# A change to a kernel

A Trainium2 kernel in raw Bass. Each change is traced through the code before it is run; then its result is given, and at the end why.

## The inputs

From the reference program:

~~~python
kernel_name = 'mk_cond_resid_d4_seqx_r4_e3e60c'
~~~

The reference program's inputs, by name, type and shape:

~~~text
x: float32 [8, 256, 1024]
itok_B_0_4: int32 [8]
condB_codebook: float32 [8]
itok_B_0_2: int32 [8]
itok_B_0_7: int32 [8]
L0_cond_weight: float32 [1024, 1024]
L0_cond_lora_A: float32 [5, 1024, 32]
L0_cond_lora_B_w: float32 [1024, 32]
L1_cond_weight: float32 [1024, 1024]
L1_cond_scale_log: float32 [1024, 8, 1]
L1_cond_lora_A: float32 [64, 1024]
L1_cond_lora_B: float32 [1024, 64]
L2_cond_W: float32 [1024, 1024]
L2_cond_lora_A: float32 [5, 1024, 32]
L2_cond_lora_B_w: float32 [1024, 32]
L3_cond_W: float32 [1024, 1024]
L3_cond_Wr: float32 [8, 1024]
L3_cond_A: float32 [8, 16, 1024]
L3_cond_B: float32 [8, 1024, 16]
~~~

## The kernel

This version passes the check below. Parts that the changes do not touch are left out, as marked.

~~~python
from contextlib import ExitStack
from math import factorial
import concourse.bass as bass
from concourse import mybir
ALU = mybir.AluOpType
ACT = mybir.ActivationFunctionType
AX = mybir.AxisListType
F32 = mybir.dt.float32
F32R = mybir.dt.float32r
I32 = mybir.dt.int32
U32 = mybir.dt.uint32
P = 128
LOG2E = 1.4426950408889634
LN2_HIGH = 0.693359375
LN2_LOW = -2.12194440054690583e-4
ROUND = 1.5 * (1 << 23)
EXP_TERMS = 8
EXP_LOW, EXP_HIGH = -87.0, 88.0
BANK = 512
class Chain:
    def __init__(self, eng, sem):
        self.eng, self.sem, self.n = eng, sem, 0
    def __call__(self, instruction):
        instruction.then_inc(self.sem, 1)
        self.n = self.n + 1
        self.eng.wait_ge(self.sem, self.n)
def build(nc, x, lab0, codebook, lab2, lab7, W0, A0, B0, W1, scale_log, A1, B1, W2, A2, B2, W3, Wr, A3, B3, out):
    BATCH, SEQ, D = x.shape
    LABELS, _, R = A0.shape
    R1 = A1.shape[0]
    E, RE, _ = A3.shape
    ER = E * RE
    KT = D // P
    G1 = scale_log.shape[1]
    LEVELS = codebook.shape[0]
    TILES = BATCH * SEQ // P
    PER_BATCH = SEQ // P
    C_H, C_LOGIT, C_LOW2 = D, D + ER, D + ER + E
    C_ALL = C_LOW2 + LABELS * R
    NR = ER + E
    assert (D, PER_BATCH, D // G1, ER, KT, LEVELS, R1, R) == (1024, 2, P, P, 8, 8, 64, 32)
    C_A = D + R
    PASSES = 3 * KT + 2
    B2_PASS, U_PASS = KT - 1, 3 * KT + 1
    HALF = KT // 2
    OFF = 2 * R
    SEL = (0, OFF + C_LOW2)
    W_TILE = C_LOW2 + 2 * R
    PART = W_TILE // 3
    Q = 32
    QUARTERS = P // Q
    SEL_PITCH = OFF + C_LOW2 + 2 * R
    def thirds(width):
        part = -(-width // 6) * 2
        return [(n * part, min(width, (n + 1) * part)) for n in range(3)]
    def pass_of(t):
        return t if t < B2_PASS else t + 1
    def splits(t):
        return t + 1 if t <= 2 * KT else t + 2
    with ExitStack() as ctx:
        def sb(name, shape, dt=F32):
            return ctx.enter_context(nc.sbuf_tensor(name, shape, dt))
        def sem(name):
            return ctx.enter_context(nc.semaphore(name))
        ident = sb("ident", [P, P])
        bp = sb("bp", [2 * R, C_ALL])
        bs = sb("bs", [P, KT, 2 * R], F32R)
        scale, rscale = sb("scale", [P, KT, G1]), sb("rscale", [P, KT, G1])
        exp_t, exp_n = sb("exp_t", [P, 2, KT, G1]), sb("exp_n", [P, KT, G1], I32)
        book = sb("book", [P, LEVELS])
        steps = sb("steps", [P, LEVELS])
        thr = sb("thr", [P, LEVELS])
        tmp8 = sb("tmp8", [P, 2 * LEVELS])
        labi = sb("labi", [1, 2 * BATCH], I32)
        labf = sb("labf", [1, 4 * BATCH])
        labu = sb("labu", [1, 2 * BATCH], I32)
        lab7i = sb("lab7i", [P, BATCH], I32)
        lab7f = sb("lab7f", [P, BATCH])
        iota_i = sb("iota_i", [P, E], I32)
        iota_f = sb("iota_f", [P, E])
        bias7 = sb("bias7", [P, BATCH, E])
        def place(name, at, shape, dt=F32):
            with ExitStack() as spot:
                if at:
                    spot.enter_context(nc.sbuf_tensor(f"{name}_at", [P, at // 4], F32))
                return spot.enter_context(nc.sbuf_tensor(name, shape, dt))
        T_LO = 42240
        hg_hi, hg_lo = place("hg_hi", 0, [P, KT, C_LOW2], F32R), place("hg_lo", T_LO, [P, KT, C_LOW2], F32R)
        w0_raw = place("w0_raw", T_LO, [P, KT, C_LOW2])
        hc_hi, hc_lo = place("hc_hi", 0, [P, KT, C_ALL], F32R), place("hc_lo", T_LO, [P, KT, C_ALL], F32R)
        h_hi, h_lo = place("h_hi", 0, [P, KT, SEL_PITCH], F32R), place("h_lo", T_LO, [P, KT, SEL_PITCH], F32R)
        q = place("q", 37120, [P, KT, P])
        ldelta = [place("ldelta0", T_LO + 37120, [P, D]), place("ldelta1", 196608, [P, D])]
        g = place("g", 84480, [P, KT, C_LOW2])
        cres = place("cres", 84480, [P, KT, C_ALL])
        a_hi, a_lo = place("a_hi", 121600, [P, D], F32R), place("a_lo", 125696, [P, D], F32R)
        bst = place("bst", 129792, [P, D], F32R)
        qtmp = place("qtmp", 133888, [P, KT, P])
        w_hi, w_lo = place("w_hi", 137984, [P, 2, KT, P], F32R), place("w_lo", 146176, [P, 2, KT, P], F32R)
        w_st = place("w_st", 154368, [P, 2, KT, P])
        a2_raw = place("a2_raw", 154368, [P, KT, LABELS * R])
        a_t = place("a_t", 162816, [P, KT, C_A])
        a0_raw = place("a0_raw", 154368, [P, KT, LABELS * R])
        low_hi = place("low_hi", 154368, [P, KT, LABELS * R], F32R)
        tsel_h, tsel_l = place("tsel_h", 159488, [P, 2, P], F32R), place("tsel_l", 160512, [P, 2, P], F32R)
        a0_hi = place("a0_hi", 126720, [P, KT, LABELS * R], F32R)
        a0_lo = place("a0_lo", 131840, [P, KT, LABELS * R], F32R)
        low_lo = place("low_lo", 162816, [P, KT, LABELS * R], F32R)
        x_st = place("x_st", 167936, [P, 2, D])
        xt = place("xt", 176128, [P, KT, P])[:]
        xt_hi, xt_lo = place("xt_hi", 180224, [P, 2, KT, P], F32R), place("xt_lo", 188416, [P, 2, KT, P], F32R)
        b3_raw = place("b3_raw", 196608, [P, KT, E, RE])
        b3_hi, b3_lo = place("b3_hi", 137984, [P, D], F32R), place("b3_lo", 146176, [P, D], F32R)
        vb_hi, vb_lo = place("vb_hi", 92672, [P, C_LOW2], F32R), place("vb_lo", 97312, [P, C_LOW2], F32R)
# ... lines 115 to 121 left out
        top_i = place("top_i", 114880, [P, 8], U32)
        def row(n, rows=slice(0, P), width=D):
            return a_t[rows, n, 0:width]
        a3_st, wr_st, b1_st, b2_st, a1_st = row(6), row(7, slice(0, E)), row(5), row(4, width=KT * R), row(3)
        b1_dup = b1_st.rearrange("p (k u r) -> p k u r", k=KT, u=2)
        b2_raw = b2_st.rearrange("p (k r) -> p k r", k=KT)
        acc = ctx.enter_context(nc.psum_tensor("acc", [P, 2, 3 * BANK], F32))
        aux = ctx.enter_context(nc.psum_tensor("aux", [P, 2 * BANK], F32))
        def in_banks(slot, h, c0, c1):
            lead = (OFF, 0)[h]
            for bank in range(3):
                a, b = max(c0, bank * PART - lead), min(c1, (bank + 1) * PART - lead)
                if a < b:
                    at = bank * BANK + a + lead - bank * PART
                    yield acc[:, slot, at:at + b - a], a, b
        def in_bank(slot, h, c0, c1):
            (where, _, _), = in_banks(slot, h, c0, c1)
            return where
        def v_columns(slot):
            return acc[:, slot, 0:2 * R] if slot == 0 else in_bank(slot, 1, C_LOW2, W_TILE)
        w3_in = [sem(f"w3_in{k}") for k in range(KT)]
        small_in, tables_in, a3_in, a2_in = sem("small_in"), sem("tables_in"), sem("a3_in"), sem("a2_in")
# ... lines 144 to 163 left out
        w_split = sem("w_split")
# ... lines 165 to 170 left out
        ld_ready = sem("ld_ready")
        ld_eye = sem("ld_eye")
        v_ready = sem("v_ready")
        n_ready = sem("n_ready")
        w1e_done = sem("w1e_done")
# ... lines 176 to 197 left out
        GLINKS = 10
        WARM, BRIDGE = 14, 16
        SELS = 4
        x_rows = x.rearrange("b s d -> (b s) d")
        out_rows = out.rearrange("b s d -> (b s) d")
        def slices(w):
            return w.rearrange("(k p) i -> p k i", p=P)
        WRITTEN = (tuple(range(KT)), tuple(range(KT)), tuple(reversed(range(KT))), tuple(range(KT)))
        def table_count(stage, k):
            return KT * stage + WRITTEN[stage].index(k) + 1
        def read_order(p):
            if p == 2 * KT:
                return tuple(reversed(range(KT)))
            if p == 2 * KT + 1:
                return tuple(reversed(range(KT - 1))) + (KT - 1,)
            return tuple(range(KT))
        def wait_used(eng, p, k):
            at = read_order(p).index(k)
            if at < KT - 1:
                eng.wait_ge(h_used, (KT - 1) * p + at + 1)
            else:
                eng.wait_ge(acc_done, p + 1)
        def a_block(m, ks=slice(0, KT)):
            return a_t[:, ks, 0:D].rearrange("p k (a f) -> p k a f", a=QUARTERS)[:, :, :, bass.ds(m * Q, Q)]
        def quartered(w):
            return w.rearrange("p k (a q) -> p k a q", a=QUARTERS)
        def tile_schedule(eng, tile):
            tile(0, 0, 0, False, True)
            tile(1, 0, 1, True, True)
            with eng.Fori(1, BATCH - 1) as b:
                for h in range(2):
                    tile(b * 2 + h, b, h, True, True)
            tile(TILES - 2, BATCH - 1, 0, True, True)
            tile(TILES - 1, BATCH - 1, 1, True, False)
            tile(TILES, BATCH, 0, True, None)
        a3_tiles = [(k, min(KT, k + 3)) for k in range(0, KT, 3)]
        def w3_at(k):
            return acc[:, 1, 0:D] if k % 2 else aux[:, :]
        def a3_at(bank, k0, k1):
            return acc[:, min(bank, 1), 2 * BANK:2 * BANK + (k1 - k0) * NR].rearrange("p (k c) -> p k c", k=k1 - k0)
        block = ctx.enter_context(nc.Block())
        @block.sync
        def _(sp):
            for h in range(2):
                sp.sem_inc(out_done[h], 32)
            def load_w2(t):
                if t >= 2:
                    sp.wait_ge(w_split, splits(t - 2))
                sp.dma_start(w_st[:, t % 2], slices(W2)[:, :, t * P:(t + 1) * P]).then_inc(w_in[t % 2], 16)
            def load_w1(n):
                sp.dma_start(row(n), W1[n * P:(n + 1) * P, :]).then_inc(w1_in[n], 16)
            for k in range(KT):
                sp.dma_start(g[:, :, k * P:(k + 1) * P], slices(W3)[:, :, k * P:(k + 1) * P]).then_inc(w3_in[k], 16)
# ... lines 251 to 257 left out
            for u in range(2):
                sp.dma_start(b1_dup[:, :, u], B1.rearrange("(k p) r -> p k r", p=P)).then_inc(lora_in, 16)
                sp.dma_start(row(3, slice(u * R1, (u + 1) * R1)), A1).then_inc(lora_in, 16)
            load_w1(0)
            load_w1(1)
# ... lines 263 to 281 left out
            load_w1(7)
            sp.wait_ge(w_split, splits(KT - 1))
            for l in range(LABELS):
                sp.dma_start(a2_raw[:, :, l * R:(l + 1) * R], A2[l].rearrange("(k p) r -> p k r", p=P)).then_inc(a2_in, 16)
            for k in range(KT):
                wait_used(sp, KT, k)
                sp.dma_start(w0_raw[:, k, 0:D], W0[k * P:(k + 1) * P, :]).then_inc(w0_in[k], 16)
                sp.dma_start(w0_raw[:, k, D:C_A], B0[k * P:(k + 1) * P, :]).then_inc(w0_in[k], 16)
            sp.wait_ge(w1e_done, KT)
            for e in range(E):
                sp.dma_start(b3_raw[:, :, e], B3[e].rearrange("(k p) r -> p k r", p=P)).then_inc(b3_in, 16)
            sp.wait_ge(a2_done, KT)
            for l in range(LABELS):
                for a in range(QUARTERS):
                    sp.dma_start(a0_raw[a * Q:(a + 1) * Q, :, l * R:(l + 1) * R],
                                 A0[l].rearrange("(a k q) r -> a q k r", a=QUARTERS, q=Q)[a]).then_inc(a0_in, 16)
            sp.wait_ge(w_split, splits(3 * KT - 1))
            sp.wait_ge(u_done, 1)
            def load_x(h, row):
                for a in range(QUARTERS):
                    f0 = a * (D // QUARTERS)
                    sp.dma_start(x_st[a * Q:(a + 1) * Q, h].rearrange("r (c f) -> r c f", c=QUARTERS),
                                 x_rows[bass.ds(row, P), f0:f0 + D // QUARTERS].rearrange("(c r) f -> r c f", r=Q)
                                 ).then_inc(x_in[h], 16)
            for t in range(2):
                load_x(t, t * P)
            BANK_2 = [list(in_banks(h, h, 0, D))[2][1] for h in range(2)]
            def tile_io(t, h, load, store):
                if load:
                    sp.wait_ge(x_tr, t * 2 + 2)
                    load_x(h, t * P + 2 * P)
                if store:
                    for bank in range(2):
                        sp.wait_ge(o_act[bank], t + 1)
                    c = BANK_2[h]
                    sp.dma_start(out_rows[bass.ds(t * P, P), 0:c], out_sb[:, h, 0:c]).then_inc(out_done[h], 16)
                    sp.wait_ge(o_dve, t + 1)
                    sp.dma_start(out_rows[bass.ds(t * P, P), c:D], out_sb[:, h, c:D]).then_inc(out_done[h], 16)
# ... lines 320 to 326 left out
            for t in range(TILES - 4, TILES):
                tile_io(t, t % 2, False, True)
            for h in range(2):
                sp.wait_ge(out_done[h], 32 * (TILES // 2 + 1))
        @block.gpsimd
        def _(pool):
            def add_eye(tile, m):
                return pool.tensor_tensor(tile[:, m, :], tile[:, m, :], ident[:], ALU.add)
            pool.memset(ident[:], 0.0).then_inc(made, 1)
            pool.wait_ge(made, 1)
            pool.affine_select(out=ident[:], in_=ident[:], compare_op=ALU.not_equal, fill=1.0, base=0,
                               pattern=[[-1, P]], channel_multiplier=1).then_inc(made, 1)
            pool.iota(iota_i[:], pattern=[[1, E]], base=0, channel_multiplier=0).then_inc(made, 1)
            pool.wait_ge(made, 3)
            pool.memset(a_lo[R1:2 * R1].bitcast(F32), 0.0).then_inc(a1_zero, 1)
            pool.wait_ge(a1_zero, 1)
            def eye_w2(t):
                pool.wait_ge(w_in[t % 2], 16 * (t // 2 + 1))
                add_eye(w_st[:, t % 2], t).then_inc(w_eye, 1)
            def eye_delta(n):
                pool.wait_ge(v_ready, n + 1)
                at = ldelta[n % 2][:, n * P:(n + 1) * P]
                pool.tensor_tensor(at, at, ident[:], ALU.add).then_inc(ld_eye, 1)
            def eye_w0(k):
                pool.wait_ge(w0_in[k], 32)
                at = w0_raw[:, k, k * P:(k + 1) * P]
                pool.tensor_tensor(at, at, ident[:], ALU.add).then_inc(w0_eye, 1)
            for k in range(KT):
                pool.wait_ge(w3_in[k], 16)
                add_eye(g[:, :, k * P:(k + 1) * P], k).then_inc(w3_eye, 1)
                if k == 0:
                    eye_w2(0)
            eye_w2(1)
            for n in range(4):
                eye_w2(n + 2)
                eye_delta(n)
            eye_w2(6)
            eye_w2(7)
            eye_delta(4)
            for k in range(KT):
                eye_w0(k)
            for n in (5, 6, 7):
                eye_delta(n)
            def label(which, b):
                return pool.value_load(labu[0:1, bass.ds(b + which * BATCH, 1)], min_val=0, max_val=LABELS - 1)
            def select(h, c, label_, parts):
                for dst, src in zip((h_hi, h_lo), parts):
                    pool.tensor_copy(dst[:, :, SEL[h] + c:SEL[h] + c + R],
                                     src[:, :, bass.ds(label_ * R, R)]).then_inc(sel_ready, 1)
            def select_both(h, l0, l2):
                select(h, 0, l0, (a0_hi, a0_lo))
                select(h, R, l2, (low_hi, low_lo))
            def twice(ap, rows):
                return ap.unsqueeze(1).to_broadcast([rows, 2, ap.shape[-1]])
            def mixer(l2, h):
                for ts, c, rows in ((tsel_h, c_hi, P), (tsel_l, c_lo, 2 * R)):
                    pool.tensor_copy(ts[0:rows, h].rearrange("p (u c) -> p u c", u=2)[:, :, R:2 * R],
                                     twice(c[0:rows, bass.ds(l2 * R, R)], rows)).then_inc(tsel_ready, 1)
            pool.wait_ge(w_split, splits(KT - 1))
            for n, ts in enumerate((tsel_h, tsel_l)):
                pool.memset(ts[:].bitcast(F32), 0.0).then_inc(zeroed, 1)
            pool.wait_ge(zeroed, 2)
            for n, (h, rows) in enumerate(((0, slice(0, 2 * R)), (1, slice(0, 2 * R)), (0, slice(2 * R, P)),
                                           (1, slice(2 * R, P)))):
                pool.tensor_copy(tsel_h[rows, h].rearrange("p (u c) -> p u c", u=2),
                                 twice(ident[rows, rows], 2 * R)).then_inc(eyed, 1)
                pool.wait_ge(eyed, n + 1)
            pool.wait_ge(tables, 2)
            first_l0, first_l2 = label(0, 0), label(1, 0)
            pool.wait_ge(a0_done, 1)
            pool.wait_ge(acc_done, PASSES)
            select(0, 0, first_l0, (a0_hi, a0_lo))
            pool.wait_ge(low_done, 1)
            select(0, R, first_l2, (low_hi, low_lo))
            pool.wait_ge(h_ready, 4 * KT)
            select_both(1, first_l0, first_l2)
            pool.wait_ge(vb_done, 5)
            for h in range(2):
                mixer(first_l2, h)
            with pool.Fori(1, BATCH) as b:
# ... lines 407 to 415 left out
        def _(act):
            act.sem_inc(acc_free, 2)
            def w_high(t, src, dst=None):
                dst = w_hi[:, t % 2] if dst is None else dst
                act.copy(dst, src).then_inc(w_hi_done, 1)
            def w2_high(t):
                act.wait_ge(w_eye, t + 1)
                w_high(t, w_st[:, t % 2])
            for k in range(KT):
                act.wait_ge(w3_t, k + 1)
                act.copy(hg_hi[:, k, 0:D], w3_at(k)).then_inc(split_hi, 1)
                if k == 0:
                    w2_high(0)
                if k in (0, 1):
                    act.wait_ge(a3_t, k + 1)
                    for bank in ((0, 1), (2,))[k]:
                        k0, k1 = a3_tiles[bank]
                        act.copy(hg_hi[:, k0:k1, C_H:C_LOW2], a3_at(bank, k0, k1)).then_inc(a3_hd, 1)
            w2_high(1)
            act.wait_ge(lora_in, 64)
            act.copy(a_hi[:], a1_st).then_inc(a1_hd, 1)
            act.wait_ge(b1_t, 1)
            act.mul(bst[:], aux[:, :], 0.5).then_inc(b1_hd, 1)
            act.wait_ge(small_in, 64)
            act.mul(bs[:, :, 0:R], b2_raw, 0.5).then_inc(b2_hd, 1)
            def copy_delta(n):
                act.wait_ge(ld_done, n + 1)
                if n >= 2:
                    act.wait_ge(w1e_done, n - 1)
                act.copy(ldelta[n % 2][:], aux[:, :]).then_inc(ld_ready, 1)
            def normalise(n):
                act.wait_ge(v_ready, n + 1)
                act.wait_ge(tables, 1)
                for gr in range(G1):
                    at = a_t[:, n, gr * P:(gr + 1) * P]
                    act.activation(at, at, ACT.Copy, scale=rscale[:, n, gr:gr + 1]).then_inc(n_ready, 1)
            def evacuate(dst, slot, row0, rows, width):
                parts = thirds(width)
                part = parts[0][1]
                banks = acc[row0:row0 + rows, slot, :].rearrange("p (n c) -> p n c", n=3)
                even = 3 if width == 3 * part else 2
                last = act.copy(dst[:, 0:even * part].rearrange("p (n c) -> p n c", n=even), banks[:, 0:even, 0:part])
                if even == 2:
                    last.then_inc(acc_part, 1)
                    last = act.copy(dst[:, 2 * part:width], banks[:, 2, 0:width - 2 * part])
                last.then_inc(acc_free, 1)
            def w2_step(t):
                act.wait_ge(acc_done, pass_of(t - 2) + 1)
                w2_high(t)
            def w1_high(n):
                act.wait_ge(w1_t, n + 1)
                act.wait_ge(acc_done, pass_of(KT + n - 2) + 1)
                w_high(n, aux[:, :].rearrange("p (k o) -> p k o", k=KT))
            def out_g(m):
                p = pass_of(m)
                act.wait_ge(acc_done, p + 1)
                evacuate(g[:, m, :], p % 2, 0, P, C_LOW2)
            def out_a(n):
                p = pass_of(KT + n)
                act.wait_ge(acc_done, p + 1)
                evacuate(a_t[:, n, :], p % 2, 0, P, C_A)
            def w0_high(k):
                act.wait_ge(w0_eye, k + 1)
                wait_used(act, KT, k)
                act.copy(hg_hi[:, k, 0:C_A], w0_raw[:, k, 0:C_A]).then_inc(split_hi, 1)
            copy_delta(0)
            w2_step(2)
            out_g(0)
            normalise(0)
            copy_delta(1)
            w2_step(3)
            out_g(1)
            normalise(1)
            copy_delta(2)
            w2_step(4)
            out_g(2)
            w2_step(5)
            out_g(3)
            normalise(2)
            copy_delta(3)
            w2_step(6)
            out_g(4)
            normalise(3)
            copy_delta(4)
            w2_step(7)
            out_g(5)
            out_g(6)
            normalise(4)
            copy_delta(5)
            act.wait_ge(acc_done, B2_PASS + 1)
            evacuate(bp[R:2 * R, :], B2_PASS % 2, 0, R, C_LOW2)
            w1_high(0)
            for k in range(6):
                w0_high(k)
            out_g(7)
            for k in range(6, KT):
                w0_high(k)
            w1_high(1)
            normalise(5)
            copy_delta(6)
            out_a(0)
            w1_high(2)
            out_a(1)
            w1_high(3)
            normalise(6)
            copy_delta(7)
            out_a(2)
            w1_high(4)
            out_a(3)
            normalise(7)
            w1_high(5)
            out_a(4)
            w1_high(6)
            out_a(5)
            w1_high(7)
            out_a(6)
            def a_high(t):
                act.wait_ge(acc_done, t)
                w_high(t, a_block(t - 2 * KT), quartered(w_hi[:, t % 2]))
            act.wait_ge(acc_done, 2 * KT)
            act.wait_ge(acc_free, 2 + 2 * KT)
            w_high(0, a_block(0, slice(0, KT - 1)), quartered(w_hi[:, 0, 0:KT - 1]))
            act.wait_ge(acc_part, KT + 1)
            act.wait_ge(a2_in, 16 * LABELS)
            act.wait_ge(w1e_done, KT)
            for k in WRITTEN[2]:
                wait_used(act, 2 * KT, k)
                act.copy(hc_hi[:, k, 0:C_LOW2], g[:, k, :]).then_inc(split_hi, 1)
                act.copy(hc_hi[:, k, C_LOW2:], a2_raw[:, k, :]).then_inc(a2_hd, 1)
            out_a(7)
            act.wait_ge(acc_free, 2 + 2 * KT + 1)
            w_high(0, a_block(0, slice(KT - 1, KT)), quartered(w_hi[:, 0, KT - 1:KT]))
            act.mul(bs[:, :, 0:R], a_t[:, :, D:C_A], 0.5).then_inc(u_hd, 1)
            a_high(2 * KT + 1)
            def out_c(m, slot):
                evacuate(cres[:, m, :], slot, 0, P, C_ALL)
            with act.Fori(0, KT // 2 - 1) as i:
                for h in range(2):
# ... lines 554 to 557 left out
            act.wait_ge(a0_in, 16 * LABELS * QUARTERS)
            act.copy(a0_hi[:], a0_raw[:]).then_inc(a0_hd, 1)
            act.wait_ge(acc_done, 3 * KT)
            out_c(6, 1)
            act.wait_ge(b3_t, 1)
            act.copy(b3_hi[:], aux[:, :]).then_inc(b3_hd, 1)
            def x_high(t, h, half):
                act.wait_ge(x_tr, t * 2 + (half + 1))
                ks = slice(half * HALF, (half + 1) * HALF)
                act.copy(xt_hi[:, h, ks, :], xt[:, ks, :]).then_inc(x_hd, 1)
            x_high(0, 0, 0)
            x_high(0, 0, 1)
            act.wait_ge(acc_done, 3 * KT + 1)
            out_c(7, 0)
            act.wait_ge(acc_free, 2 + 3 * KT + 1)
            act.copy(low_hi[:], cres[:, :, C_LOW2:]).then_inc(low_hd, 1)
            for k in WRITTEN[3]:
                wait_used(act, U_PASS, k)
                act.copy(h_hi[:, k, OFF:OFF + C_LOW2], cres[:, k, 0:C_LOW2]).then_inc(split_hi, 1)
            act.wait_ge(acc_done, PASSES)
            evacuate(bp[0:R, :], 1, R, R, C_ALL)
            def split_bp():
                act.wait_ge(bp_added, 2)
                act.wait_ge(h_ready, 4 * KT)
                for half in range(2):
                    act.copy(c_hi[half * 2 * R:half * 2 * R + R, :], bp[0:R, C_LOW2:C_ALL]).then_inc(vb_hd, 1)
                for half in range(2):
                    act.copy(vb_hi[half * 2 * R:(half + 1) * 2 * R, :], bp[:, 0:C_LOW2]).then_inc(vb_hd, 1)
            def tile(t, b, h, finish, ahead):
                if finish:
                    act.wait_ge(v_tr, t)
                    act.copy(vt[:], aux[:, BANK:BANK + P]).then_inc(v_hd, 1)
                if ahead:
                    if finish:
                        act.wait_ge(main_done, t)
                    x_high(t + 1, 1 - h, 0)
                if finish:
                    act.wait_ge(mix_done, t)
                    act.copy(vm[:], aux[:, BANK + P:BANK + 2 * P]).then_inc(m_hd, 1)
                    act.wait_ge(d_ready, t)
                    act.activation(gate[:, 24:25], gate[:, 25:26], ACT.Exp).then_inc(e_ready, 1)
# ... lines 599 to 602 left out
                if finish:
                    act.wait_ge(g_tr, t)
                    act.copy(hgt_h[:], aux[:, BANK + 2 * P:BANK + 3 * P]).then_inc(g_hd, 1)
                    act.wait_ge(out_done[1 - h], (b + h) * 32)
                    for bank, (where, c0, c1) in enumerate(list(in_banks(1 - h, 1 - h, 0, D))[:2]):
                        act.wait_ge(o_done, t * 3 + (bank - 2))
                        act.copy(out_sb[:, 1 - h, c0:c1], where).then_inc(o_act[bank], 1)
            tile_schedule(act, tile)
        @block.vector
        def _(dve):
            link = Chain(dve, dve_chain)
            def w_low(t, src, count, dst=None, high=None):
                dst, high = (w_lo[:, t % 2], w_hi[:, t % 2]) if dst is None else (dst, high)
                dve.wait_ge(w_hi_done, count)
                dve.tensor_tensor(dst, src, high.bitcast(F32), ALU.subtract).then_inc(w_split, 1)
            def w2_low(t):
                w_low(t, w_st[:, t % 2], t + 1)
# ... lines 620 to 643 left out
            link(dve.tensor_scalar(book[:], book[:], tmp8[:, 10:11], None, ALU.mult))
            link(dve.tensor_tensor(thr[:, 0:7], book[:, 0:7], book[:, 1:8], ALU.add))
            link(dve.tensor_scalar(thr[:, 0:7], thr[:, 0:7], 0.5, None, ALU.mult))
            link(dve.tensor_tensor(steps[:, 0:7], book[:, 1:8], book[:, 0:7], ALU.subtract))
            def th(j):
                return thr[:, j:j + 1]
            link(dve.tensor_tensor(th(1), th(1), th(3), ALU.min))
            link(dve.tensor_tensor(th(5), th(5), th(3), ALU.max))
            link(dve.tensor_tensor(th(0), th(0), th(1), ALU.min))
            link(dve.tensor_tensor(th(6), th(6), th(5), ALU.max))
            link(dve.tensor_scalar(th(2), th(2), th(1), th(3), ALU.max, ALU.min))
            link(dve.tensor_scalar(th(4), th(4), th(3), th(5), ALU.max, ALU.min))
            xs, n_f, r_, p_ = scale[:], rscale[:], exp_t[:, 0], exp_t[:, 1]
            link(dve.tensor_scalar(xs, xs, EXP_LOW, EXP_HIGH, ALU.max, ALU.min))
            link(dve.tensor_scalar(n_f, xs, LOG2E, ROUND, ALU.mult, ALU.add))
            link(dve.tensor_scalar(n_f, n_f, ROUND, None, ALU.subtract))
            link(dve.scalar_tensor_tensor(out=r_, in0=n_f, scalar=-LN2_HIGH, in1=xs, op0=ALU.mult, op1=ALU.add))
            link(dve.scalar_tensor_tensor(out=r_, in0=n_f, scalar=-LN2_LOW, in1=r_, op0=ALU.mult, op1=ALU.add))
            link(dve.tensor_scalar(p_, r_, 1.0 / factorial(EXP_TERMS), None, ALU.mult))
            for d in range(EXP_TERMS - 1, 0, -1):
                link(dve.scalar_tensor_tensor(out=p_, in0=p_, scalar=1.0 / factorial(d), in1=r_,
                                              op0=ALU.add, op1=ALU.mult))
            link(dve.tensor_scalar(p_, p_, 1.0, None, ALU.add))
            link(dve.tensor_scalar(n_f, n_f, 127.0, float(1 << 23), ALU.add, ALU.mult))
            link(dve.tensor_copy(exp_n[:], n_f))
            link(dve.tensor_tensor(xs, p_, exp_n[:].bitcast(F32), ALU.mult))
            dve.reciprocal(rscale[:], xs).then_inc(tables, 1)
            def labels():
# ... lines 672 to 674 left out
                link(dve.tensor_scalar(labf[:, nb:], labf[:, 0:nb], 0.0, float(LABELS), ALU.is_lt, ALU.mult))
                link(dve.tensor_tensor(labf[:, 0:nb], labf[:, 0:nb], labf[:, nb:], ALU.add))
                link(dve.tensor_scalar(labf[:, 0:nb], labf[:, 0:nb], 0.0, LABELS - 1.0, ALU.max, ALU.min))
                dve.tensor_copy(labu[:], labf[:, 0:nb]).then_inc(tables, 1)
                dve.wait_ge(made, 3)
                link(dve.tensor_copy(iota_f[:], iota_i[:]))
                link(dve.tensor_copy(lab7f[:], lab7i[:]))
                for b in range(BATCH):
                    last = dve.tensor_scalar(bias7[:, b, :], iota_f[:], lab7f[:, b:b + 1], 5.0, ALU.is_equal, ALU.mult)
                link(last)
            def split_b2():
                dve.wait_ge(b2_hd, 1)
                dve.scalar_tensor_tensor(out=bs[:, :, R:], in0=b2_raw, scalar=0.5, in1=bs[:, :, 0:R].bitcast(F32),
                                         op0=ALU.mult, op1=ALU.subtract).then_inc(b2_done, 1)
            def quantise(x, part, steps_=None):
                n = a_t[:, x, 0:D].rearrange("p (k i) -> p k i", k=KT)
                if part == 0:
                    dve.wait_ge(n_ready, G1 * (x + 1))
                    link(dve.tensor_scalar(q[:], n, th(0), steps[:, 0:1], ALU.is_gt, ALU.mult))
                for j in steps_ or ((1, 2), (3, 4), (5, 6))[part]:
                    link(dve.tensor_scalar(qtmp[:], n, th(j), steps[:, j:j + 1], ALU.is_gt, ALU.mult))
                    link(dve.tensor_tensor(q[:], q[:], qtmp[:], ALU.add))
                if part == 2:
                    link(dve.scalar_tensor_tensor(out=n, in0=q[:], scalar=book[:, 0:1],
                                                  in1=scale[:, x, :].unsqueeze(2).to_broadcast([P, KT, P]),
                                                  op0=ALU.add, op1=ALU.mult))
                    dve.wait_ge(ld_eye, x + 1)
                    dve.tensor_tensor(row(x), row(x), ldelta[x % 2][:], ALU.add).then_inc(w1e_done, 1)
            def add_delta(x):
                dve.wait_ge(w1_in[x], 16)
                dve.wait_ge(ld_ready, x + 1)
                dve.tensor_tensor(row(x), row(x), ldelta[x % 2][:], ALU.add).then_inc(v_ready, 1)
            def add_bp(rows, slot, psum_rows, width):
                for bank, (c0, c1) in enumerate(thirds(width)):
                    last = dve.tensor_tensor(bp[rows, c0:c1], acc[psum_rows, slot, bank * BANK:bank * BANK + c1 - c0],
                                             bp[rows, c0:c1], ALU.add)
                    if bank < 2:
                        last.then_inc(bp_part, 1)
                last.then_inc(bp_added, 1)
            def w1_low(n):
                w_low(n, aux[:, :].rearrange("p (k o) -> p k o", k=KT), KT + n + 1)
            def w0_low(k):
                dve.wait_ge(split_hi, KT + k + 1)
                dve.tensor_tensor(hg_lo[:, k, 0:C_A], w0_raw[:, k, 0:C_A], hg_hi[:, k, 0:C_A].bitcast(F32),
                                  ALU.subtract).then_inc(h_ready, 1)
            w2_low(2)
            add_delta(0)
            split_b2()
            quantise(0, 0)
            quantise(0, 1)
            w2_low(3)
            add_delta(1)
            quantise(0, 2)
# ... lines 728 to 745 left out
            dve.wait_ge(acc_part, B2_PASS + 1)
            add_bp(slice(R, 2 * R), B2_PASS % 2, slice(R, 2 * R), C_LOW2)
            w1_low(0)
            w0_low(0)
# ... lines 750 to 776 left out
            def a_low(ks, count):
                w_low(0, a_block(0, ks), count, quartered(w_lo[:, 0, ks]), quartered(w_hi[:, 0, ks]))
# ... lines 779 to 798 left out
            dve.wait_ge(b3_hd, 1)
            dve.tensor_tensor(b3_lo[:], aux[:, :], b3_hi[:].bitcast(F32), ALU.subtract).then_inc(b3_done, 1)
            def x_turn(t, h, half, load):
                dve.wait_ge(x_in[h], 16 * QUARTERS * load)
                if not isinstance(t, int) or t:
                    dve.wait_ge(x_hd, t * 2 + (half - 1))
                    dve.wait_ge(x_split, t * 2 + (half - 1))
                dve.sem_inc(x_seen, 1)
                ks = slice(half * HALF, (half + 1) * HALF)
                dve.transpose(xt.rearrange("p k (c r) -> p c k r", r=Q)[:, :, ks].bitcast(U32),
                              x_st[:, h].rearrange("p (c k q) -> p c k q", c=QUARTERS, q=Q)[:, :, ks].bitcast(U32)
                              ).then_inc(x_tr, 1)
            def x_low(t, h, half):
                dve.wait_ge(x_hd, t * 2 + (half + 1))
                ks = slice(half * HALF, (half + 1) * HALF)
                dve.tensor_tensor(xt_lo[:, h, ks, :], xt[:, ks, :],
                                  xt_hi[:, h, ks, :].bitcast(F32), ALU.subtract).then_inc(x_split, 1)
# ... lines 816 to 833 left out
            def split_bp():
                dve.wait_ge(vb_hd, 2)
                dve.tensor_tensor(c_lo[0:R], bp[0:R, C_LOW2:C_ALL], c_hi[0:R].bitcast(F32), ALU.subtract).then_inc(vb_done, 1)
                dve.wait_ge(vb_hd, 3)
                dve.tensor_tensor(vb_lo[0:2 * R], bp[:, 0:C_LOW2], vb_hi[0:2 * R].bitcast(F32),
                                  ALU.subtract).then_inc(vb_done, 1)
            def tile(t, b, h, finish, ahead):
# ... lines 841 to 882 left out
                if finish:
# ... lines 884 to 888 left out
                    where, c0, c1 = list(in_banks(s, s, 0, D))[2]
                    dve.tensor_copy(out_sb[:, s, c0:c1], where).then_inc(o_dve, 1)
            base = link.n
            tile_schedule(dve, tile)
        @block.tensor
        def _(pe):
            def turn_tile(dst, src):
                return pe.transpose(dst, src, ident[0:src.shape[0], 0:src.shape[0]])
            TABLES = ((hg_hi, hg_lo), (hg_hi, hg_lo), (hc_hi, hc_lo))
            WIDTHS = (C_LOW2, C_A, C_ALL)
            def tile_of(stage, k, at, slot, pairs, banks=(0, 1, 2)):
                pe.wait_ge(h_ready, table_count(stage, k))
                if stage == 2:
                    pe.wait_ge(a2_done, WRITTEN[2].index(k) + 1)
                for n, (a, b) in enumerate(pairs):
                    for bank in banks:
                        c0, c1 = thirds(WIDTHS[stage])[bank]
                        last = pe.matmul(acc[0:a.shape[-1], slot, bank * BANK:bank * BANK + c1 - c0],
                                         a[:, k, :], b[:, k, c0:c1], start=(at == 0 and n == 0),
                                         stop=(at == KT - 1 and n == len(pairs) - 1), skip_group_check=True)
                if 2 in banks:
                    last.then_inc(h_used if at < KT - 1 else acc_done, 1)
            def three_pairs(stage, h):
                hi, lo = TABLES[stage]
                return (w_hi[:, h], hi), (w_hi[:, h], lo), (w_lo[:, h], hi)
            def small_pass(stage, p):
                hi, lo = TABLES[stage]
                for at, k in enumerate(read_order(p)):
                    tile_of(stage, k, at, p % 2, ((bs, hi), (bs[:, :, 0:R], lo)))
            def turn_w3(k):
                pe.wait_ge(w3_eye, k + 1)
                if k >= 2:
                    pe.wait_ge(h_ready, k - 1)
                for n in range(KT):
                    last = turn_tile(w3_at(k)[:, n * P:(n + 1) * P], g[:, n, k * P:(k + 1) * P])
                last.then_inc(w3_t, 1)
            pe.wait_ge(made, 2)
            for _ in range(WARM):
                turn_tile(acc[:, 0, 2 * BANK:2 * BANK + P], ident[:])
            turn_w3(0)
            def turn_a3(tiles):
                for c0, c1, st in ((0, ER, a3_st), (ER, NR, wr_st)):
                    for bank in tiles:
                        k0, k1 = a3_tiles[bank]
                        for k in range(k0, k1):
                            last = turn_tile(a3_at(bank, k0, k1)[:, k - k0, c0:c1], st[:, k * P:(k + 1) * P])
                last.then_inc(a3_t, 1)
            for _ in range(BRIDGE):
                turn_tile(acc[:, 0, 2 * BANK:2 * BANK + P], ident[:])
            pe.wait_ge(a3_in, 32)
            turn_a3((0, 1))
            pe.wait_ge(w_split, 1)
            tile_of(0, 0, 0, 0, three_pairs(0, 0), (0, 1))
            for k in range(KT):
# ... lines 943 to 951 left out
                if k == KT - 1:
                    pe.wait_ge(lora_in, 64)
                    pe.wait_ge(h_ready, KT - 1)
                    for n in range(KT):
                        last = turn_tile(aux[:, n * P:(n + 1) * P], b1_dup[:, n].rearrange("p u r -> p (u r)"))
                    last.then_inc(b1_t, 1)
                tile_of(0, k, k, 0, three_pairs(0, 0), (0, 1, 2) if k else (2,))
            def delta(n):
                if n == 0:
                    pe.wait_ge(b1_done, 1)
                    pe.wait_ge(a1_zero, 1)
                    pe.wait_ge(a1_done, 1)
                elif n < 6:
                    pe.wait_ge(ld_ready, n)
                else:
                    pe.wait_ge(w_split, splits(KT + 2 * n - 11))
                for a, first in ((a_hi, True), (a_lo, False)):
                    for bank in range(2):
                        cols = slice(bank * BANK, (bank + 1) * BANK)
                        last = pe.matmul(aux[:, cols], bst[:, n * P:(n + 1) * P], a[:, cols], start=first, stop=not first,
                                         skip_group_check=True)
                last.then_inc(ld_done, 1)
            def turn_w1(n):
                pe.wait_ge(w1e_done, n + 1)
                if n in (0, 2, 4):
                    pe.wait_ge(ld_ready, 6 + n // 2)
                else:
                    pe.wait_ge(w_split, splits(KT + n - 1))
                for k in range(KT):
                    last = turn_tile(aux[:, k * P:(k + 1) * P], a_t[:, n, k * P:(k + 1) * P])
                last.then_inc(w1_t, 1)
            DELTA_FIRST = {3: 2, 4: 3, 5: 4, 7: 5}
            DELTA_AT = {(1, 1): 0, (1, 6): 1, (9, 6): 6, (11, 6): 7}
            TURN_W1_AT = 3
            def one_pass(stage, p, t):
                pe.wait_ge(w_split, splits(t))
                pe.wait_ge(acc_free, p + 1)
                for at, k in enumerate(read_order(p)):
                    if (p, at) in DELTA_AT:
                        delta(DELTA_AT[p, at])
                    if at == TURN_W1_AT and KT <= p < 2 * KT:
                        turn_w1(p - KT)
                    if at == KT - 1 and p == 2 * KT + 1:
                        pe.wait_ge(w_split, splits(t) + 1)
                    tile_of(stage, k, at, p % 2, three_pairs(stage, t % 2))
            for p in range(1, 2 * KT + 1):
                if p in DELTA_FIRST:
                    delta(DELTA_FIRST[p])
                if p == B2_PASS:
                    pe.wait_ge(b2_done, 1)
                    pe.wait_ge(acc_free, p + 1)
                    small_pass(0, p)
                    continue
                if p == B2_PASS + 2:
                    pe.wait_ge(bp_added, 1)
                one_pass(0 if p <= KT else 1, p, p if p < B2_PASS else p - 1)
            one_pass(2, 2 * KT + 1, 2 * KT)
            with pe.Fori(0, KT // 2 - 1) as i:
                for h in range(2):
                    m = i * 2 + h
                    pe.wait_ge(w_split, m + 2 * KT + 3)
                    pe.wait_ge(acc_free, m + 2 * KT + 3)
                    for k in range(KT):
                        tile_of(2, k, k, h, three_pairs(2, (h + 1) % 2))
            pe.wait_ge(b3_in, 16 * E)
            pe.wait_ge(w_split, splits(2 * KT - 1))
            for k in range(KT):
                last = turn_tile(aux[:, k * P:(k + 1) * P], b3_raw[:, k].rearrange("p e r -> p (e r)"))
            last.then_inc(b3_t, 1)
            one_pass(2, 3 * KT, 3 * KT - 1)
# ... lines 1022 to 1024 left out
            def three(dst, a, b, start=False, stop=False):
                (ah, al), (bh, bl) = a, b
                for n, (p, q) in enumerate(((ah, bh), (ah, bl), (al, bh))):
                    last = pe.matmul(dst, p, q, start=start and n == 0, stop=stop and n == 2, skip_group_check=True)
                return last
            def tile(t, b, h, finish, ahead):
                s = 1 - h
                def products(k, slot, banks):
                    for n, (a, b) in enumerate(((xt_hi, h_hi), (xt_hi, h_lo), (xt_lo, h_hi))):
                        for bank in banks:
                            c0 = (0, OFF)[slot] + bank * PART
                            last = pe.matmul(acc[:, slot, bank * BANK:bank * BANK + PART],
                                             a[:, slot, k, :], b[:, k, c0:c0 + PART],
                                             start=(k == 0 and n == 0), stop=False, skip_group_check=True)
                    return last
                if ahead is not None:
                    pe.wait_ge(x_split, t * 2 + 2)
                    if finish:
                        if isinstance(t, int) and t == 1:
                            pe.wait_ge(bp_added, 2)
                            pe.wait_ge(b3_done, 1)
# ... lines 1046 to 1055 left out
                for k in range(KT):
# ... lines 1057 to 1062 left out
                    if finish and k == 0:
                        pe.wait_ge(v_out, t)
                        turn_tile(aux[:, BANK:BANK + P], v_sb[:].rearrange("p u c -> p (u c)")).then_inc(v_tr, 1)
                    if finish and k == 2:
                        pe.wait_ge(v_split, t)
# ... lines 1068 to 1096 left out
_INS = ['x', 'itok_B_0_4', 'condB_codebook', 'itok_B_0_2', 'itok_B_0_7', 'L0_cond_weight', 'L0_cond_lora_A',
        'L0_cond_lora_B_w', 'L1_cond_weight', 'L1_cond_scale_log', 'L1_cond_lora_A', 'L1_cond_lora_B',
        'L2_cond_W', 'L2_cond_lora_A', 'L2_cond_lora_B_w', 'L3_cond_W', 'L3_cond_Wr', 'L3_cond_A', 'L3_cond_B']
def kernel(**inputs):
# ... lines 1101 to 1106 left out
    for name in _INS:
        a = _np.ascontiguousarray(inputs[name])
        arrays[f"in_{name}_dram"] = a
        args.append(nc.dram_tensor(f"in_{name}_dram", a.shape, _mybir.dt.from_np(a.dtype), kind="ExternalInput").ap())
    shape = inputs['x'].shape
    args.append(nc.dram_tensor("out_0_dram", shape, _mybir.dt.float32, kind="ExternalOutput").ap())
# ... lines 1113 to 1116 left out
~~~

## The check

Each version is built for the chip and then run in the instruction-level simulator with its race detector on. The run must end, and the outputs must be finite and agree with the reference within bounds. A version can fail by a data race, a semaphore race, a deadlock, NaN or inf, wrong values, a read of memory that it has not written, or a refusal by the build. The simulator fills memory that was never written with NaN and refuses most reads of bytes that still belong to an earlier tile.

## Change 1, to the kernel above

~~~diff
--- before.py
+++ after.py
@@ -51,7 +51,7 @@
     QUARTERS = P // Q
     SEL_PITCH = OFF + C_LOW2 + 2 * R
     def thirds(width):
-        part = -(-width // 6) * 2
+        part = min(-(-width // 6) * 2, BANK) if width < C_ALL else BANK
         return [(n * part, min(width, (n + 1) * part)) for n in range(3)]
     def pass_of(t):
         return t if t < B2_PASS else t + 1
@@ -90,7 +90,12 @@
         hc_hi, hc_lo = place("hc_hi", 0, [P, KT, C_ALL], F32R), place("hc_lo", T_LO, [P, KT, C_ALL], F32R)
         h_hi, h_lo = place("h_hi", 0, [P, KT, SEL_PITCH], F32R), place("h_lo", T_LO, [P, KT, SEL_PITCH], F32R)
         q = place("q", 37120, [P, KT, P])
-        ldelta = [place("ldelta0", T_LO + 37120, [P, D]), place("ldelta1", 196608, [P, D])]
+        ldelta0, ldelta1 = place("ldelta0", T_LO + 37120, [P, D]), place("ldelta1", 196608, [P, D])
+        ldelta_tail = [place(f"ldelta_tail{u}", 33792 + u * T_LO, [P, BANK]) for u in range(2)]
+        def ldelta(n):
+            if n == 6:
+                return [(tail[:], slice(u * BANK, (u + 1) * BANK)) for u, tail in enumerate(ldelta_tail)]
+            return [((ldelta0, ldelta1)[n % 2][:], slice(0, D))]
         g = place("g", 84480, [P, KT, C_LOW2])
         cres = place("cres", 84480, [P, KT, C_ALL])
         a_hi, a_lo = place("a_hi", 121600, [P, D], F32R), place("a_lo", 125696, [P, D], F32R)
@@ -345,7 +350,8 @@
                 add_eye(w_st[:, t % 2], t).then_inc(w_eye, 1)
             def eye_delta(n):
                 pool.wait_ge(v_ready, n + 1)
-                at = ldelta[n % 2][:, n * P:(n + 1) * P]
+                c0 = n * P
+                at = next(piece[:, c0 - c.start:c0 - c.start + P] for piece, c in ldelta(n) if c.start <= c0 < c.stop)
                 pool.tensor_tensor(at, at, ident[:], ALU.add).then_inc(ld_eye, 1)
             def eye_w0(k):
                 pool.wait_ge(w0_in[k], 32)
@@ -440,9 +446,11 @@
             act.mul(bs[:, :, 0:R], b2_raw, 0.5).then_inc(b2_hd, 1)
             def copy_delta(n):
                 act.wait_ge(ld_done, n + 1)
-                if n >= 2:
+                if n >= 2 and n != 6:
                     act.wait_ge(w1e_done, n - 1)
-                act.copy(ldelta[n % 2][:], aux[:, :]).then_inc(ld_ready, 1)
+                for piece, c in ldelta(n):
+                    last = act.copy(piece, aux[:, c])
+                last.then_inc(ld_ready, 1)
             def normalise(n):
                 act.wait_ge(v_ready, n + 1)
                 act.wait_ge(tables, 1)
@@ -511,15 +519,15 @@
             for k in range(6, KT):
                 w0_high(k)
             w1_high(1)
+            copy_delta(6)
             normalise(5)
-            copy_delta(6)
             out_a(0)
             w1_high(2)
             out_a(1)
             w1_high(3)
             normalise(6)
+            out_a(2)
             copy_delta(7)
-            out_a(2)
             w1_high(4)
             out_a(3)
             normalise(7)
@@ -699,11 +707,15 @@
                                                   in1=scale[:, x, :].unsqueeze(2).to_broadcast([P, KT, P]),
                                                   op0=ALU.add, op1=ALU.mult))
                     dve.wait_ge(ld_eye, x + 1)
-                    dve.tensor_tensor(row(x), row(x), ldelta[x % 2][:], ALU.add).then_inc(w1e_done, 1)
+                    plus_delta(x).then_inc(w1e_done, 1)
+            def plus_delta(x):
+                for piece, c in ldelta(x):
+                    last = dve.tensor_tensor(a_t[:, x, c], a_t[:, x, c], piece, ALU.add)
+                return last
             def add_delta(x):
                 dve.wait_ge(w1_in[x], 16)
                 dve.wait_ge(ld_ready, x + 1)
-                dve.tensor_tensor(row(x), row(x), ldelta[x % 2][:], ALU.add).then_inc(v_ready, 1)
+                plus_delta(x).then_inc(v_ready, 1)
             def add_bp(rows, slot, psum_rows, width):
                 for bank, (c0, c1) in enumerate(thirds(width)):
                     last = dve.tensor_tensor(bp[rows, c0:c1], acc[psum_rows, slot, bank * BANK:bank * BANK + c1 - c0],
@@ -981,7 +993,7 @@
                     last = turn_tile(aux[:, k * P:(k + 1) * P], a_t[:, n, k * P:(k + 1) * P])
                 last.then_inc(w1_t, 1)
             DELTA_FIRST = {3: 2, 4: 3, 5: 4, 7: 5}
-            DELTA_AT = {(1, 1): 0, (1, 6): 1, (9, 6): 6, (11, 6): 7}
+            DELTA_AT = {(1, 1): 0, (1, 6): 1, (10, 0): 6, (12, 0): 7}
             TURN_W1_AT = 3
             def one_pass(stage, p, t):
                 pe.wait_ge(w_split, splits(t))
~~~

### Trace

1. Hunks in order.
   - `thirds`: at width C_ALL the part becomes BANK. This touches the matmul columns in acc, `evacuate` and `add_bp`.
   - `ldelta` becomes a function. n = 6 uses two new 2048-byte tensors at 33792 and T_LO + 33792; the other n keep the old pair.
   - `eye_delta`: the Pool add goes to the piece that holds column n*P.
   - `copy_delta`: n = 6 loses its w1e_done wait and becomes two copies, the last of which increments ld_ready.
   - ACT order: copy_delta(6) moves ahead of normalise(5), and copy_delta(7) behind out_a(2).
   - DVE: `plus_delta` adds piece by piece.
   - PE: delta(6) moves from (9, 6) to (10, 0), and delta(7) from (11, 6) to (12, 0).

2. The widths come first. q sits at 37120, directly after hg_hi, and 37120 / 32 = 1160 = C_LOW2, so E = 8. T_LO = 42240 gives C_ALL = 1320. C_A = 1056.
   - thirds(1160) has part 388 and thirds(1056) has part 352, both as before.
   - thirds(1320) was 440, 440, 440 and is now 512, 512, 296.

3. Does a 512-column part fit? `bank * BANK:bank * BANK + c1 - c0` covers a whole 2 KiB bank, and the Trainium skill's PSUM page allows one matmul 512 fp32 columns in one bank. It fits exactly.

4. In `evacuate` at 1320, `width == 3 * part` was true (1320) and is now false (1536), so even = 2.
   - The first copy moves dst[0:1024] from banks 0 and 1 and increments acc_part; the second moves 296 columns and increments acc_free.
   - acc_free therefore still rises once per pass.
   - The printed acc_part waits are `B2_PASS + 1` = 8 and `KT + 1` = 9. out_g gives 8 and the first bp evacuation gives 1, all before any C_ALL evacuation. Neither wait can be met early by the new increments.
   - Readers of cres wait on acc_free, whose increment is on the second copy. ScalarE's queue is strict FIFO, but the fit with the detector's rule for the first copy's writes is not shown by these lines. This stays a minor doubt.

5. Does ACT or PE block on the new order of delta(6)?
   - PE in pass 10, at 0: delta(6) waits `splits(KT + 2*6 - 11)` = splits(9) = 10, which covers the low split of W1 tile 1. one_pass(1, 10, 9) already waits splits(9), so nothing is added.
   - ACT: copy_delta(6) follows w1_high(1), whose acc_done wait is pass_of(7) + 1 = 9. It then waits ld_done 7. PE pass 10 also needs acc_free 11, meaning 9 evacuations beyond the initial 2: out_g(0..7) and bp. All of these precede copy_delta(6).
   - turn_w1(2) at (10, 3) waits ld_ready 7, which copy_delta(6) gives, and w1e_done 3 from earlier rows. No cycle appears.

6. delta(7) at (12, 0) waits splits(11) = 12, as its pass does.
   - Pass 12 also waits acc_free 13, which is out_a(1) (2 + 9 + 2).
   - ACT then does out_a(2) (pass 11), followed by copy_delta(7), which waits ld_done 8 and w1e_done 6.
   - turn_w1(4) at (12, 3) waits ld_ready 8. out_a(2) needs only acc_done 12, the end of pass 11, so it comes free. This closes on the printed lines; the DVE calls for rows 5 to 7 are left out.

7. Which bytes do the tails cover? `place(f"ldelta_tail{u}", 33792 + u * T_LO, [P, BANK])` covers 33792 to 35840 in each partition, plus the same span from T_LO.
   - 33792 = 8 * 1056 * 4, the end of a table packed at pitch C_A.
   - However, hg_hi is `[P, KT, C_LOW2]`, so its row pitch is 4640 bytes. Row k = 7 starts at 32480, and stage 1 uses its columns 0 to 1056, bytes 32480 to 36704.
   - tail 0 is therefore hg_hi[:, 7, 328:840], and tail 1 is the same columns of hg_lo, since hg_lo starts at T_LO.

8. Is that row still live? `w0_high(k)` writes `hg_hi[:, k, 0:C_A]` for k = 6, 7 before w1_high(1), and w0_low fills hg_lo.
   - TABLES[1] is `(hg_hi, hg_lo)`. Stage 1 runs passes 9 to 16, each reading `b[:, k, c0:c1]` for k = 7 over columns 0 to 1056.
   - copy_delta(6) comes at pass 10, with seven passes still to read row 7. The W0 values in columns 328 to 840 are replaced by delta values, so the result would be wrong even on a lucky order.

9. Is the ACT overwrite ordered with those reads?
   - Pass 9's row 7 is read before delta(6) on PE, matmuls complete in program order, and ACT waits ld_done 7. That side is ordered.
   - Pass 10 reads row 7 at position 7, after turn_w1(2) at position 3, which waits ld_ready 7. That is ordered too, after the overwrite. The ACT write alone may raise no race; it leaves wrong data.

10. Next is the Pool write. For n = 6, c0 = 768, which falls in the second piece, so `at` is columns 256 to 384 of tail 1, that is hg_lo[:, 7, 584:712].
    - `eye_delta` waits only `v_ready` 7, given by DVE's add_delta(6) after ld_ready 7. It then writes in place.
    - PE reads hg_lo[:, 7] in pass 10 and each later pass as the pair `(w_hi, lo)`. v_ready comes from ACT's copy and DVE's add, and neither printed wait follows PE's row 7.
    - In the other direction, PE sees this write through `w1e_done` 7, which turn_w1(6) awaits in pass 14.
    - Between ld_ready 7 and that wait, passes 10 to 13 read row 7 with no printed order against Pool's write. Where add_delta(6) stands in DVE's list is left out. Moving it changes which pass collides, but an order would need a wait enclosing a whole row 7 read, and no printed line has one.

11. Two accesses nearby: the DVE reads of the tails wait on ld_ready and ld_eye, and their two adds write disjoint halves of the row. Their operands are legal SBUF tensors, and no new tensor extends past an existing extent.

12. The tails lie on the live row 7 of the stage 1 W0 tables. The clobbered weights make the values wrong on every schedule. During the run, Pool's identity add into tail 1 is unordered with PE's reads of hg_lo row 7, and a detector that is on should report that before any output is compared. The forecast is a data race, with wrong values as the runner-up.

Verdict before the run: it fails with a data race (chance of passing: 4 in 100).

### Result

The version read memory that it had not written, or went out of bounds.

~~~text
RuntimeError: Attempt to read data for sbuf tensor hg_hi (id: 25) accessed memory that's potentially conflicting with
  - ldelta_tail0 (line 86, 
~~~

## Trying a fix

Steps 7 and 8 found this fault. The refused read of `hg_hi` is row 7 of stage 1, and `ldelta_tail0` holds its columns 328 to 840. Id 25 and line 86 are the message's own; it is cut after line 86. Stage 1 tables need pitch C_A, in both halves.

~~~diff
--- before.py
+++ after.py
@@ -87,5 +87,6 @@
         T_LO = 42240
         hg_hi, hg_lo = place("hg_hi", 0, [P, KT, C_LOW2], F32R), place("hg_lo", T_LO, [P, KT, C_LOW2], F32R)
-        w0_raw = place("w0_raw", T_LO, [P, KT, C_LOW2])
+        w0_raw = place("w0_raw", T_LO, [P, KT, C_A])
+        ha_hi, ha_lo = place("ha_hi", 0, [P, KT, C_A], F32R), place("ha_lo", T_LO, [P, KT, C_A], F32R)
         hc_hi, hc_lo = place("hc_hi", 0, [P, KT, C_ALL], F32R), place("hc_lo", T_LO, [P, KT, C_ALL], F32R)
         h_hi, h_lo = place("h_hi", 0, [P, KT, SEL_PITCH], F32R), place("h_lo", T_LO, [P, KT, SEL_PITCH], F32R)
@@ -486,5 +487,5 @@
                 act.wait_ge(w0_eye, k + 1)
                 wait_used(act, KT, k)
-                act.copy(hg_hi[:, k, 0:C_A], w0_raw[:, k, 0:C_A]).then_inc(split_hi, 1)
+                act.copy(ha_hi[:, k, 0:C_A], w0_raw[:, k, 0:C_A]).then_inc(split_hi, 1)
             copy_delta(0)
             w2_step(2)
@@ -728,5 +729,5 @@
             def w0_low(k):
                 dve.wait_ge(split_hi, KT + k + 1)
-                dve.tensor_tensor(hg_lo[:, k, 0:C_A], w0_raw[:, k, 0:C_A], hg_hi[:, k, 0:C_A].bitcast(F32),
+                dve.tensor_tensor(ha_lo[:, k, 0:C_A], w0_raw[:, k, 0:C_A], ha_hi[:, k, 0:C_A].bitcast(F32),
                                   ALU.subtract).then_inc(h_ready, 1)
             w2_low(2)
@@ -907,5 +908,5 @@
             def turn_tile(dst, src):
                 return pe.transpose(dst, src, ident[0:src.shape[0], 0:src.shape[0]])
-            TABLES = ((hg_hi, hg_lo), (hg_hi, hg_lo), (hc_hi, hc_lo))
+            TABLES = ((hg_hi, hg_lo), (ha_hi, ha_lo), (hc_hi, hc_lo))
             WIDTHS = (C_LOW2, C_A, C_ALL)
             def tile_of(stage, k, at, slot, pairs, banks=(0, 1, 2)):
~~~

Packed tables end at 33792, where the tails begin. New row k covers only old rows up to k, already released by `wait_used`; stage 2 rewrites rows in reverse, over rows k and above, and waits `w1e_done` KT. The tails reuse stage 0's row 7, last read in pass 8. No space is added. The remaining risk is the left-out DVE order: a quantise(5) placed before w1_low(1) would deadlock against the moved copy_delta(6). Chance of passing: 83 in 100.

The patched version passed the check.

The run confirms that change 1 passes once stage 1 packs its rows at C_A; the patched version was not run on a chip. The patch cures the fault and gives up no part of the change. No run tested a hunk alone. That the refused read was row 7 of stage 1 is inferred from the code. The forecast's deadlock risk was a guess at left-out DVE lines, and it did not occur.

## Why change 1 failed

The rule comes from the stated check: most reads of bytes that another tensor has since written are refused, here the read of `hg_hi`. Before change 1 neither `ldelta` buffer lay inside the stage 1 rows: `ldelta0` starts where `hg_lo` ends and `ldelta1` where `a_t` ends, so no delta was written over W0. A chip would be harmed: by the code, PE would multiply by delta values in place of W0 (not run).

The trace in hindsight. Steps 7 to 9 found the cause, and their figures recount correctly. Step 7 also named the missing piece: 33792 is "the end of a table packed at pitch C_A", which is the pitch that the patched version gives stage 1.

Step 12 went wrong: it ranked the Pool race of step 10 first, "a detector that is on should report that before any output is compared", and weighed it only against wrong values. It did not apply the check's own rule that most reads of bytes still belonging to an earlier tile are refused.

Step 9 had already placed such a read: pass 10's row 7 comes "after the overwrite", because `turn_w1(2)` waits `ld_ready` 7. That read is certain on the printed order. `three_pairs` also puts `hi` before `lo`, so the read of `hg_hi` comes before that pass's read of `hg_lo` for the same row.

The second fault named, Pool's add into `hg_lo` row 7, is not in the printed message, and it cannot occur in the patched version. The packed `ha_lo` ends where tail 1 begins, and the last stage 0 read of `hg_lo` row 7, in pass 8, precedes `ld_done` 7.

Step 10's "no printed line has one" was too strong for pass 10 alone. `w1_high(3)` waits `acc_done` 11, which follows pass 10's row 7, and `w1_low(3)` waits on that copy through `w_hi_done`. An `add_delta(6)` placed after it on DVE would put Pool's write behind that read. Pass 11's row 7 stays unordered with that write wherever `add_delta(6)` stands, unless a left-out line adds a wait. ACT's `normalise(6)` waits `v_ready` 7 before `out_a(2)` and `w1_high(4)`, its first waits for the end of pass 11, and no printed wait of PE up to that row follows `ld_eye` 7. Step 4's doubt about `thirds` was no fault here, since the repair leaves that line alone.

To carry over. When a new tensor is placed inside an existing table's address range, compute the table's rows from its declared pitch, and follow every later read of those rows, ordered ones too: here the simulator refuses such a read before any value is compared.
